# A change to a kernel

A Trainium2 kernel in raw Bass. Each change is traced through the code before it is run; then its result is given, and at the end why.

## The inputs

The reference program's inputs, by name, type and shape:

~~~text
x: float32 [8, 256, 128]
ctx_1024: float32 [8, 512, 128]
g_xattn: float32 [1]
g_ffn: float32 [1]
L0_xattn_ln_gamma: float32 [128]
L0_xattn_ln_beta: float32 [128]
L0_xattn_w_q: float32 [128, 1024]
L0_xattn_w_kv: float32 [128, 2048]
L0_xattn_w_out: float32 [1024, 128]
L0_xattn_b_out: float32 [128]
L0_xattn_gate: float32 [1]
L0_ffn_gate_w: float32 [128, 8]
L0_ffn_w1: float32 [8, 128, 512]
L0_ffn_w2: float32 [8, 512, 128]
~~~

## The kernel

This version passes the check below. Parts that the changes do not touch are left out, as marked.

~~~python
from contextlib import ExitStack
import concourse.bass as bass
from concourse import mybir
F32 = mybir.dt.float32
F32R = mybir.dt.float32r
F16 = mybir.dt.float16
BF16 = mybir.dt.bfloat16
U32 = mybir.dt.uint32
ALU = mybir.AluOpType
ACT = mybir.ActivationFunctionType
AX = mybir.AxisListType
P = 128
def gated_block(nc, x, ctx_1024, g_xattn, g_ffn, ln_gamma, ln_beta, w_q, w_kv, w_out, b_out, gate,
                gate_w, w1, w2, out):
    B, SQ, D = x.shape
    SK = ctx_1024.shape[1]
    INNER = w_q.shape[1]
    DH = 64
    H = INNER // DH
    PAIRS = H // 2
    QT = SQ // P
    KT = SK // P
    TT = B * QT
    E, _, F = w1.shape
    FT = F // P
    CAP = 160
    SLOTS = E * CAP
    ST_TILES = SLOTS // P
    SCALE = float(DH) ** -0.5
    EPS = 1e-5
    KQ = SK + SQ
    H_KHI, H_QHI, H_KLO, H_QLO = 0, SK, KQ, KQ + SK
    HLW = 2 * KQ
    LIFT = 7.0
    AHEAD = 2
    DROPPED = 4096.0
    ROW = 2 * D + 2
    R_X, R_ID, R_PROB = D, 2 * D, 2 * D + 1
    table = nc.dram_tensor("experts_table", (SLOTS, ROW), F32).ap()
    with ExitStack() as ctx:
        def sb(name, shape, dt):
            return ctx.enter_context(nc.sbuf_tensor(name, shape, dt))
        def pb(name, shape, dt=F32):
            return ctx.enter_context(nc.psum_tensor(name, shape, dt))
# ... lines 45 to 52 stand in the diff
        w_hi = sb("w_hi", [P, 3 * INNER], F32R)
        w_lo = sb("w_lo", [P, 3 * INNER], F32R)
        wo = sb("wo", [P, PAIRS, D], F32)
        bo = sb("bo", [P, D], F32)
        X1 = sb("X1", [P, TT, D], F32)
        ctx_raw = sb("ctx_raw", [P, KT, D], F32)
# ... lines 59 to 68 left out
        MX = sb("MX", [P, 2, QT, 2], F32)
        NB = sb("NB", [P, 2, QT, 2], F32)
# ... lines 71 to 74 left out
        mv = sb("mv", [P, TT, 2], F32)
        vv = sb("vv", [P, TT], F32)
        rstd = sb("rstd", [P, TT], F32)
        mhalf = sb("mhalf", [P, TT], F32)
        gw = sb("gw", [P, E], F32)
        row = sb("row", [P, QT, ROW], F32)
# ... lines 81 to 87 stand in the diff
        prob1 = sb("prob1", [P, QT], F32)
        cand = sb("cand", [P, QT, E], F32)
        winners = sb("winners", [P, QT, E], F32)
        iota_e = sb("iota_e", [P, QT, E], F32)
        first = sb("first", [P, QT], F32)
        hot_padded = sb("hot_padded", [P, QT + 3, E], BF16)
        hot = hot_padded[:, 2:2 + QT, :]
        tri = sb("tri", [P, P], BF16)
        ones_bf = sb("ones_bf", [P, P], BF16)
        taken = sb("taken", [P, E], F32)
        rank = sb("rank", [P, QT, E], F32)
# ... lines 99 to 104 stand in the diff
        empty = sb("empty", [P, ST_TILES], F32)
        target = sb("target", [P, ST_TILES], U32)
        w1s = sb("w1s", [P, E, F], F32)
        xT_hi = sb("xT_hi", [P, 2, SQ], F32R)
        xT_lo = sb("xT_lo", [P, 2, SQ], F32R)
        XN = sb("XN", [P, QT, D], F32)
        XS = sb("XS", [P, SQ], F32)
        zeros = sb("zeros", [P, SLOTS // 2 // P * ROW], F32)
        w2s = sb("w2s", [P, E, FT, D], F32)
# ... lines 114 to 116 left out
        hT = VL[:].rearrange("p k h d -> p (k h d)").bitcast(F32)[:, 0:2 * FT * CAP]\
# ... lines 118 to 121 left out
        psCD = pb("psCD", [P, 1024])
        psEF = pb("psEF", [P, 1024])
        psO = pb("psO", [P, 512])
        psX = pb("psX", [P, 512])
        ps_logits = psEF[:, 768:768 + QT * E]
        ps_ranks = psX[:, 0:(QT + 1) * E]
# ... lines 128 to 133 stand in the diff
        bo_in = sem("bo_in")
        bo_scaled = sem("bo_scaled")
        x_biased = sem("x_biased")
        ctx_in = sem("ctx_in")
        exp_w_in = sem("exp_w_in")
        w2_in = sem("w2_in")
        ident_zero = sem("ident_zero")
        ident_ready = sem("ident_ready")
        pool_consts = sem("pool_consts")
        row_consts = sem("row_consts")
        stats_done = sem("stats_done")
        mv_done = sem("mv_done")
        vv_done = sem("vv_done")
        rstd_done = sem("rstd_done")
        xn_done = sem("xn_done")
        xstats_done = sem("xstats_done")
        xmv_done = sem("xmv_done")
        xvv_done = sem("xvv_done")
        xrstd_done = sem("xrstd_done")
# ... lines 153 to 155 left out
        xt_psum = sem("xt_psum")
        xt_f32 = sem("xt_f32")
        xt_hi_done = sem("xt_hi_done")
        xt_lo_done = sem("xt_lo_done")
# ... lines 160 to 166 left out
        bias_done = sem("bias_done")
# ... lines 168 to 184 left out
        zeros_done = sem("zeros_done")
        tok_done = sem("tok_done")
        tokt_psum = sem("tokt_psum")
        tokt_done = sem("tokt_done")
        logit_psum = sem("logit_psum")
        route = sem("route")
# ... lines 191 to 196 stand in the diff
        xet_done = sem("xet_done")
        h_psum = sem("h_psum")
        h_done = sem("h_done")
        y_psum = sem("y_psum")
        y_done = sem("y_done")
        yrow_psum = sem("yrow_psum")
# ... lines 203 to 215 left out
        def is_last(b):
            return isinstance(b, int) and b == B - 1
        def is_first(b):
            return isinstance(b, int) and b == 0
# ... lines 220 to 222 left out
        def v_group(b, hp):
            if hp >= PAIRS - 2:
                return None if is_last(b) else (b + 1, 0, hp - PAIRS + 2)
            return (b, 0, hp + 2) if hp < 2 else (b, 1, hp - 2)
        OT_STEPS = {4: (0, 0), 6: (0, 1), 0: (1, 2), 2: (1, 3)}
        def ot_group(b, hp):
            if hp not in OT_STEPS or (is_first(b) and OT_STEPS[hp][0]):
# ... lines 230 to 234 left out
        CTX_STEP = 1
        VALUES_BEHIND = 2
        def next_pair(b, hp, k):
            return (b, hp + k) if hp + k < PAIRS else (b + 1, hp + k - PAIRS)
        HALF = INNER // 2
        W_PARTS = [(c, half) for half in range(2) for c in (1, 0, 2)]
        def w_cols(part):
            c, half = W_PARTS[part]
            return slice(c * INNER + half * HALF, c * INNER + (half + 1) * HALF)
        X_STATS_STEP, XN_STEP, X_STEP = 0, 1, 4
        def x_tiles(b):
            return range(b * QT, b * QT + QT)
        def x_bank(b):
            return psEF[:, 768:768 + SQ] if b else psO
        def kq_bank(j):
            return psCD if j == 1 else psEF
        def score_bank(qt):
            return psCD if qt else psAB
        V_BANKS = [psX, psO]
        psV = psEF[:, 0:512]
        FFN_BANKS = [psAB[:, 0:512], psCD[:, 0:512]]
# ... lines 256 to 262 stand in the diff
        LATE_ROWS = 3
        block = ctx.enter_context(nc.Block())
        @block.sync
        def _(sp):
            def load_w(part):
                c, half = W_PARTS[part]
                cols = slice(half * HALF, (half + 1) * HALF)
                src = w_q[:, cols] if c == 0 else w_kv[:, (c - 1) * INNER + half * HALF:(c - 1) * INNER + (half + 1) * HALF]
                sp.dma_start(wraw[:, w_cols(part)], src).then_inc(w_in[part], 16)
            sp.dma_start(X1[:, 0:QT, :], x_t[:, 0:QT, :]).then_inc(x_in, 16)
# ... lines 273 to 280 stand in the diff
            for i, g in enumerate((g_xattn, gate, g_ffn)):
                sp.dma_start(gates[:, i:i + 1], g.rearrange("(o n) -> o n", o=1).to_broadcast([P, 1])).then_inc(tgates_in, 16)
            def x1_store(b):
                sp.wait_ge(x1_done, B - 1 + QT if is_last(b) else b + 1)
                sp.dma_start(out_b[b], x_now).then_inc(x1_out, 16)
            sp.dma_start(bo[:], b_out.rearrange("(o n) -> o n", o=1).to_broadcast([P, D])).then_inc(bo_in, 16)
            sp.dma_start(wo[:], w_out.rearrange("(c p) n -> p c n", p=P)).then_inc(wo_in, 16)
            sp.dma_start(gw[:], gate_w).then_inc(exp_w_in, 16)
            sp.wait_ge(ctxt_psum, 1)
            sp.dma_start(ctx_raw[:], ctx_t[1]).then_inc(ctx_in, 16)
            sp.dma_start(w1s[:, 0, :], w1[0]).then_inc(exp_w_in, 16)
            def transpose_parts(j, qt):
                par = j % 2
                sp.wait_ge(plo_done, 2 * j + qt + 1)
                if j >= 2 and qt == 0:
                    sp.wait_ge(pv_done, j - 1)
                sp.dma_start_transpose(PT[:, par, qt].rearrange("p s h k n -> p (s h k) n"),
                                       PARTS[:, par, qt].rearrange("p s n -> p (s n)")).then_inc(pt_in[qt][par], 16)
            def batch(b):
                for j, hp in slots(b):
                    if hp == 0 and b == 1:
                        for e in range(E):
                            sp.dma_start(w2s[:, e], w2[e].rearrange("(c p) d -> p c d", p=P)).then_inc(w2_in, 16)
                    if is_first(b) and hp:
                        sp.dma_start(w1s[:, hp, :], w1[hp]).then_inc(exp_w_in, 16)
                    if hp == CTX_STEP + 1 and b + 2 < B:
                        sp.wait_ge(ctxt_psum, b + 2)
                        sp.dma_start(ctx_raw[:], ctx_t[b + 2]).then_inc(ctx_in, 16)
                    for qt in range(QT):
                        transpose_parts(j, qt)
                    if hp == MOMENTS_STEP and not is_first(b):
# ... lines 312 to 314 left out
            sp.wait_ge(scattered, 32 + 16 * TT)
            for i in range(3):
                tiles = slice(4 * i, min(4 * i + 4, ST_TILES))
                sp.dma_start(xe[:, tiles, :], table.rearrange("(t p) d -> p t d", p=P)[:, tiles, :]).then_inc(xe_in[i], 16)
            sp.wait_ge(x1_out, 16 * B)
            sp.wait_ge(out_done, 16 * ST_TILES)
        @block.gpsimd
        def _(pool):
            pool.memset(ident[:], 0.0).then_inc(ident_zero, 1)
            pool.wait_ge(ident_zero, 1)
# ... lines 325 to 335 stand in the diff
            pool.wait_ge(row_consts, 1)
            pool.wait_ge(xn_done, QT)
            pool.memset(zeros[:], 0.0).then_inc(zeros_done, 1)
            pool.memset(ones_bf[:], 1.0).then_inc(ident_zero, 1)
            pool.wait_ge(ident_zero, 2)
            pool.affine_select(out=tri[:], in_=ones_bf[:], compare_op=ALU.is_ge, fill=0.0, base=0,
                               pattern=[[1, P]], channel_multiplier=-1).then_inc(pool_consts, 1)
# ... lines 343 to 349 stand in the diff
                cs = w_cols(part)
                pool.wait_ge(w_hi_done, part + 1)
                pool.tensor_tensor(w_lo[:, cs], wraw[:, cs], w_hi[:, cs].bitcast(F32), ALU.subtract)\
                    .then_inc(w_lo_rest_done, 1)
            pool.wait_ge(zeros_done, 1)
            for i in range(2):
                half_rows = slice(i * SLOTS // 2, (i + 1) * SLOTS // 2)
# ... lines 357 to 369 stand in the diff
                                            oob_is_err=False).then_inc(scattered, 16)
            def batch(b):
                for j, hp in slots(b):
                    for qt in range(QT):
                        par = hp % 2
                        pool.wait_ge(phi_done[qt], j + 1)
                        if j >= 2:
                            pool.wait_ge(pt_in[qt][par], transposed_value(j - 2))
                        pool.tensor_tensor(PARTS[:, par, qt, 1], P32[:, par, qt], PARTS[:, par, qt, 0],
# ... lines 379 to 384 stand in the diff
                        pool.tensor_tensor(X1[:, i:i + QT, :], X1[:, i:i + QT, :],
# ... lines 386 to 391 stand in the diff
            token_rstd(B - 1)
            scatter(B - 1)
            pool.wait_ge(x1_out, 16 * B)
            pool.wait_ge(target_done, 2)
            for t in range(ST_TILES):
                pool.wait_ge(final_done, t + 1)
                pool.indirect_dma_start(out=out_rows, out_offset=bass.IndirectOffsetOnAxis(target[:, t:t + 1], 0),
                                        in_=yrows[:, t, :], in_offset=None, bounds_check=TT * P - 1,
                                        oob_is_err=False).then_inc(out_done, 16)
        @block.scalar
        def _(act):
            def split_w(part):
                cs = w_cols(part)
                act.wait_ge(w_in[part], 16)
# ... lines 406 to 417 stand in the diff
                act.wait_ge(ctxt_psum, b + 1)
                act.activation(cT_hi[:, b % 2, :], psX[:], ACT.Copy).then_inc(ctxt_hi_done, 1)
            def kq_hi(b, hp):
                j = b * PAIRS + hp
                act.wait_ge(kq_psum, j + 1)
                act.activation(HL[:, hp % 2, H_KHI:H_KHI + KQ], kq_bank(j)[:, 0:KQ], ACT.Copy).then_inc(kq_hi_done, 1)
            def v_hi(b, half, kt, bank=psV):
                n = b * 2 * KT + half * KT + kt
                act.wait_ge(v_psum, n + 1)
                act.activation(VH[:, kt, 8 * half:8 * half + 8, 0:DH],
                               bank[:].rearrange("p (h d) -> p h d", d=DH), ACT.Copy).then_inc(v_hi_done, 1)
            def tokt_copy(b, bank=psX):
                act.wait_ge(tokt_psum, b + 1)
                act.activation(tT[:], bank[:, 0:QT * P], ACT.Copy).then_inc(tokt_done, 1)
            def router_exp(b):
                act.wait_ge(route, b * ROUTE + 2)
                act.activation(lexp[:], cand[:], ACT.Exp).then_inc(lexp_done, 1)
            def ot_copy(b, i, bank=psX):
                act.wait_ge(ot_psum, b * 4 + i + 1)
                if i < 2 and not is_first(b):
                    act.wait_ge(proj_psum, b)
                act.activation(OT[:, 4 * i:4 * i + 4, :], bank[:].rearrange("p (t c) -> p t c", c=P),
                               ACT.Copy).then_inc(ot_done, 1)
            def exps(b, hp, qt):
                j = b * PAIRS + hp
                par = hp % 2
                act.wait_ge(bias_done, 2 * j + qt + 1)
                if j >= 2:
# ... lines 446 to 452 stand in the diff
                act.wait_ge(exp_done, 2 * j + 2)
                if j >= 2:
                    act.wait_ge(pt_in[1][hp % 2], transposed_value(j - 2))
# ... lines 456 to 461 stand in the diff
            kq_hi(0, 0)
            kq_hi(0, 1)
            for part in range(3, 6):
                split_w(part)
            v_hi(0, 0, 0, V_BANKS[0])
            v_hi(0, 0, 1, V_BANKS[1])
            act.wait_ge(tgates_in, 48)
            act.activation(tgates[:], gates[:], ACT.Tanh).then_inc(tgate_done, 1)
            def batch(b):
                for j, hp in slots(b):
                    if not (is_last(b) and hp + AHEAD >= PAIRS):
                        kq_hi(*next_pair(b, hp, AHEAD))
                    exps(b, hp, 0)
                    exps(b, hp, 1)
                    if ot_group(b, hp):
                        ot_copy(*ot_group(b, hp))
                    if hp == X_STEP and not is_last(b):
                        xt_hi(b + 1)
                    if hp == CTX_STEP and not is_last(b):
                        ctxt_hi(b + 1)
                    if hp == TOKT_STEP and not is_first(b):
                        tokt_copy(b - 1)
                    if v_group(b, hp):
                        v_hi(*v_group(b, hp))
                    phi_second(b, hp)
                    if hp == LOGITS_STEP and not is_first(b):
                        router_exp(b - 1)
            each_batch(batch)
            ot_copy(B - 1, 2, psEF[:, 512:1024])
            ot_copy(B - 1, 3, FFN_BANKS[0])
            tokt_copy(B - 1, FFN_BANKS[1])
            router_exp(B - 1)
            def rows_in(i):
                n = min(4, ST_TILES - 4 * i)
                act.wait_ge(xet_psum, i + 1)
                act.activation(xeT[:, 512 * i:512 * i + n * P], FFN_BANKS[i % 2][:, 0:n * P], ACT.Copy).then_inc(xet_done, 1)
            rows_in(0)
            rows_in(1)
            for e in range(E):
                if e == LATE_ROWS:
                    rows_in(2)
                for i in range(2):
# ... lines 504 to 506 left out
                    act.activation(hT[:, e % 2, 2 * i:2 * i + 2, :],
                                   psEF2[:, i, 0:2 * CAP].rearrange("p (f c) -> p f c", f=2), ACT.Relu).then_inc(h_done, 1)
        @block.vector
        def _(dve):
            def x_moments(b):
                for t in x_tiles(b):
                    dve.bn_stats(stats[:, t, :], X1[:, t, :]).then_inc(xstats_done, 1)
                for t in x_tiles(b):
                    dve.wait_ge(xstats_done, t + 1)
# ... lines 516 to 531 stand in the diff
            def xt_lo(b):
                dve.wait_ge(xt_hi_done, b + 1)
                dve.tensor_tensor(xT_lo[:, b % 2, :], XS[:], xT_hi[:, b % 2, :].bitcast(F32),
                                  ALU.subtract).then_inc(xt_lo_done, 1)
            def ctxt_lo(b):
                dve.wait_ge(ctxt_hi_done, b + 1)
                dve.tensor_tensor(cT_lo[:, b % 2, :], psX[:], cT_hi[:, b % 2, :].bitcast(F32), ALU.subtract).then_inc(ctxt_lo_done, 1)
            def kq_lo(b, hp):
# ... lines 540 to 542 left out
                dve.tensor_tensor(hl[:, H_KLO:H_KLO + KQ], kq_bank(j)[:, 0:KQ],
                                  hl[:, H_KHI:H_KHI + KQ].bitcast(F32), ALU.subtract).then_inc(kq_lo_done, 1)
            def v_lo(b, half, kt, bank=psV):
                n = b * 2 * KT + half * KT + kt
                dve.wait_ge(v_hi_done, n + 1)
                dve.tensor_tensor(VL[:, kt, 8 * half:8 * half + 8, :], bank[:].rearrange("p (h d) -> p h d", d=DH),
                                  VH[:, kt, 8 * half:8 * half + 8, 0:DH], ALU.subtract).then_inc(v_lo_done, 1)
            def row_max(b, hp, qt):
                j = b * PAIRS + hp
                par = hp % 2
                dve.wait_ge(score_psum, 2 * j + qt + 1)
# ... lines 554 to 561 stand in the diff
                if j >= 2:
                    dve.wait_ge(pt_in[0][hp % 2], transposed_value(j - 2))
                dve.tensor_copy(PARTS[:, hp % 2, 0, 0], P32[:, hp % 2, 0]).then_inc(phi_done[0], 1)
            def normalise_heads(b, hp):
                j = b * PAIRS + hp
                sums = psO[:, 0:2 * QT * (DH + 1)].rearrange("p (g d) -> p g d", d=DH + 1)
# ... lines 568 to 570 left out
                if hp % 2 == 0 and not is_first(b):
                    dve.wait_ge(ot_psum, b * 4 - 4 + hp // 2 + 1)
                o = O[:, :, P * hp:P * hp + P].rearrange("p q (h d) -> p h q d", h=2)
                dve.tensor_tensor(o, sums[:, :, 0:DH].rearrange("p (h q) d -> p h q d", h=2),
                                  rden[:, hp % 2, :].rearrange("p (h q) -> p h q", h=2).unsqueeze(3)
                                  .to_broadcast([P, 2, QT, DH]), ALU.mult).then_inc(norm_done, 1)
            def add_attention(b, banks=None):
# ... lines 578 to 580 left out
                if banks:
                    for q, bank in enumerate(banks):
                        dve.scalar_tensor_tensor(out=x_now[:, q, :], in0=bank[:, 0:D], scalar=gscale[:, 0:1],
                                                 in1=X1[:, b * QT + q, :], op0=ALU.mult, op1=ALU.add).then_inc(x1_done, 1)
                    return
                dve.scalar_tensor_tensor(out=x_now, in0=psX[:, 0:QT * D].rearrange("p (q d) -> p q d", q=QT),
                                         scalar=gscale[:, 0:1], in1=X1[:, bass.ds(b * QT, QT), :], op0=ALU.mult,
                                         op1=ALU.add).then_inc(x1_done, 1)
            def token_moments(b):
                dve.wait_ge(x1_done, B - 1 + QT if is_last(b) else b + 1)
                dve.tensor_copy(mark[:], gscale[:])
                for q in range(QT):
                    dve.bn_stats(stats[:, q, :], x_now[:, q, :]).then_inc(stats_done, 1)
                dve.wait_ge(stats_done, b * QT + QT)
                dve.tensor_copy(mark[:], gscale[:])
# ... lines 596 to 602 stand in the diff
                    dve.tensor_scalar(tok[:, q, :], x_now[:, q, :], mv[:, q, 0:1], rstd[:, q:q + 1], ALU.subtract,
                                      ALU.mult).then_inc(tok_done, 1)
            def wide(a):
                return a.unsqueeze(2).to_broadcast([P, QT, E])
            def choose(b):
                n = b * ROUTE
                lg = ps_logits.rearrange("p (t e) -> p t e", e=E)
                dve.wait_ge(logit_psum, b + 1)
# ... lines 611 to 622 stand in the diff
                ranks = ps_ranks.rearrange("p (t e) -> p t e", e=E)
# ... lines 624 to 647 stand in the diff
            split_w(0)
            ctxt_lo(0)
            xt_lo(0)
            split_w(1)
# ... lines 652 to 657 stand in the diff
                for j, hp in slots(b):
                    row_max(b, hp, 0)
# ... lines 660 to 684 stand in the diff
                        choose(b - 1)
                    if hp == RANKS_STEP and not is_first(b):
                        place(b - 1)
                    if is_first(b) and hp == BO_STEP:
                        dve.wait_ge(tgate_done, 1)
                        dve.tensor_tensor(gscale[:], tgates[:, 0:1], tgates[:, 1:2], ALU.mult).then_inc(gscale_done, 1)
                        dve.wait_ge(gscale_done, 1)
# ... lines 692 to 697 stand in the diff
            add_attention(B - 1, [psX, psEF[:, 0:512]])
            token_moments(B - 1)
            tokens(B - 1)
            choose(B - 1)
            place(B - 1)
            for i in range(3):
                dve.wait_ge(xe_in[i], 16)
            dve.tensor_scalar(empty[:], xe[:, :, R_ID], 0.0, DROPPED, ALU.is_equal, ALU.mult).then_inc(target_done, 1)
            dve.wait_ge(target_done, 1)
            dve.scalar_tensor_tensor(out=target[:], in0=xe[:, :, R_ID], scalar=-1.0, in1=empty[:], op0=ALU.add,
                                     op1=ALU.add).then_inc(target_done, 1)
            def y_rows(i):
                dve.wait_ge(yrow_psum, i + 1)
                for n in range(2):
                    t = 2 * i + n
                    dve.scalar_tensor_tensor(out=yrows[:, t, :], in0=FFN_BANKS[i % 2][:, P * n:P * n + P],
                                             scalar=xe[:, t, R_PROB:R_PROB + 1], in1=xe[:, t, R_X:R_X + D],
                                             op0=ALU.mult, op1=ALU.add).then_inc(final_done, 1)
            for e in range(E):
                dve.wait_ge(y_psum, e + 1)
                dve.tensor_copy(yT[:, e * CAP:(e + 1) * CAP], [psO, psX][e % 2][:, 0:CAP]).then_inc(y_done, 1)
# ... lines 719 to 722 left out
        def _(pe):
# ... lines 724 to 728 left out
            ef_free = []
            def wait_x(free_when):
                if x_free[0]:
                    pe.wait_ge(*x_free[0])
                x_free[0] = free_when
# ... lines 734 to 739 left out
            def k_project(b, hp):
# ... lines 741 to 743 left out
                elif j > AHEAD:
                    pe.wait_ge(kq_lo_done, j)
                    for free_when in ef_free:
                        pe.wait_ge(*free_when)
                    ef_free.clear()
# ... lines 749 to 751 left out
            def q_project(b, hp):
                q_cols = slice(P * hp, P * hp + P)
                if hp == 0:
                    pe.wait_ge(xt_lo_done, b + 1)
                matmul3(kq_bank(b * PAIRS + hp)[:, SK:KQ], w_hi[:, q_cols], w_lo[:, q_cols], xT_hi[:, b % 2, :],
                        xT_lo[:, b % 2, :])\
                    .then_inc(kq_psum, 1)
            def v_project(b, half, kt, bank=psV, behind=None):
                v_free = (v_lo_done, b * 2 * KT + half * KT + kt + 1)
                if behind is not None:
                    pe.wait_ge(kq_lo_done, min(behind + 1, B * PAIRS))
                    ef_free.append(v_free)
                elif bank is psX:
                    wait_x(v_free)
                else:
                    pe.wait_ge(xt_f32, 1)
# ... lines 768 to 771 left out
            def scores(b, hp, qt):
                j = b * PAIRS + hp
                hl = HL[:, hp % 2, :]
                if qt == 0:
# ... lines 776 to 778 left out
                if j:
                    pe.wait_ge(exp_done, 2 * j - 2 + qt + 1)
                for k, q in ((H_KHI, H_QHI), (H_KLO, H_QHI), (H_KHI, H_QLO)):
                    for h in range(2):
                        rows = slice(64 * h, 64 * h + 64)
                        last = pe.matmul(score_bank(qt)[:, SK * h:SK * h + SK], hl[rows, q + P * qt:q + P * qt + P],
                                         hl[rows, k:k + SK], start=(q == H_QHI and k == H_KHI), stop=(q == H_QLO))
                last.then_inc(score_psum, 1)
            def values(b, hp):
                j = b * PAIRS + hp
                par = hp % 2
# ... lines 790 to 795 left out
                for qt in range(QT):
                    pe.wait_ge(pt_in[qt][par], transposed_value(j))
                    for h in range(2):
                        head = 2 * hp + h
                        g = (h * QT + qt) * (DH + 1)
                        for kt in range(KT):
                            phi, plo = PT[:, par, qt, 0, h, kt, :], PT[:, par, qt, 1, h, kt, :]
# ... lines 803 to 808 left out
            def o_transposes(b, i, bank=psX):
# ... lines 810 to 812 left out
                for n in range(4):
                    pair, qt = divmod(4 * i + n, QT)
                    last = pe.transpose(bank[:, P * n:P * n + P], O[:, qt, P * pair:P * pair + P], ident[:])
                last.then_inc(ot_psum, 1)
            def tok_transposes(b, bank=psX):
                if bank is psX:
                    wait_x((tokt_done, b + 1))
                pe.wait_ge(tok_done, b * QT + QT)
                for q in range(QT):
                    last = pe.transpose(bank[:, P * q:P * q + P], tok[:, q, :], ident[:])
                last.then_inc(tokt_psum, 1)
# ... lines 824 to 830 stand in the diff
                    last = pe.matmul(ps_logits[:, E * q:E * q + E], tT[:, P * q:P * q + P], gw[:], start=True, stop=True)
# ... lines 832 to 839 stand in the diff
                last.then_inc(pos_psum, 1)
            def project_last(b, pairs):
                if not pairs[0]:
                    pe.wait_ge(*x_free[0])
                pe.wait_ge(ot_done, b * 4 + (pairs[-1] + 1) // 2)
                for qt in range(QT):
                    dst = [psX, psEF][qt][:, 0:D]
                    for pair in pairs:
                        last = pe.matmul(dst, OT[:, pair * QT + qt, :], wo[:, pair, :], start=(pair == 0),
# ... lines 849 to 851 left out
            def project(b):
# ... lines 853 to 855 left out
                for qt in range(QT):
                    dst = psX[:, D * qt:D * qt + D]
                    for pair in range(PAIRS):
                        last = pe.matmul(dst, OT[:, pair * QT + qt, :], wo[:, pair, :], start=(pair == 0),
# ... lines 860 to 862 left out
            def x_transposes(b, behind=None):
                if b:
                    pe.wait_ge(kq_lo_done, behind + 1)
                    ef_free.append((xt_f32, b + 1))
                pe.wait_ge(xn_done, b * QT + QT)
                for q in range(QT):
                    last = pe.transpose(x_bank(b)[:, P * q:P * q + P], XN[:, q, :], ident[:])
                last.then_inc(xt_psum, 1)
# ... lines 871 to 881 left out
            def batch(b):
                for j, hp in slots(b):
                    ahead = not (is_last(b) and hp + AHEAD >= PAIRS)
                    scores(b, hp, 0)
                    scores(b, hp, 1)
                    if ahead:
                        if is_first(b) and hp == 2:
# ... lines 889 to 891 left out
                    if hp == RANKS_STEP and not is_first(b):
# ... lines 893 to 895 left out
                    if hp == PROJECT_STEP and not is_first(b):
                        project(b - 1)
                    if hp == CTX_STEP and not is_last(b):
# ... lines 899 to 901 left out
                    if hp == TOKT_STEP and not is_first(b):
# ... lines 903 to 905 left out
                    if hp == X_STEP and not is_last(b):
                        x_transposes(b + 1, j + AHEAD)
                    if hp == LOGITS_STEP and not is_first(b):
                        logits(b - 1, min(j + AHEAD, B * PAIRS - 1))
                if is_last(b):
                    values(b, PAIRS - 2)
                    pe.wait_ge(kq_lo_done, B * PAIRS)
                    for free_when in ef_free:
# ... lines 914 to 923 left out
            pe.wait_ge(w2_in, 16 * E)
# ... lines 925 to 940 left out
            def up(e):
                for i in range(2):
                    if e:
                        pe.wait_ge(h_done, 2 * e - 1 + i)
                    for f in (2 * i, 2 * i + 1):
                        last = pe.matmul(psEF2[:, i, (f % 2) * CAP:(f % 2) * CAP + CAP], w1s[:, e, P * f:P * f + P],
                                         xeT[:, e * CAP:(e + 1) * CAP], start=True, stop=True)
                    last.then_inc(h_psum, 1)
            def down(e):
# ... lines 950 to 952 left out
                for f in range(FT):
                    last = pe.matmul([psO, psX][e % 2][:, 0:CAP], w2s[:, e, f, :], hT[:, e % 2, f, :],
# ... lines 955 to 958 left out
            for e in range(E):
# ... lines 960 to 965 left out
                for i in range(OUT_GROUPS - 1):
                    if ROWS_AFTER[i] == e - 2:
                        rows_out(i)
                    if ROWS_AFTER[i] == e - 1 and e == E - 1:
                        rows_out(i)
            down(E - 1)
# ... lines 972 to 976 left out
def kernel(**inputs):
# ... lines 978 to 987 left out
    for i, (shape, dtype) in enumerate(_OUTS):
# ... lines 989 to 996 left out
~~~

## The check

Each version is built for the chip and then run in the instruction-level simulator with its race detector on. The run must end, and the outputs must be finite and agree with the reference within bounds. A version can fail by a data race, a semaphore race, a deadlock, NaN or inf, wrong values, a read of memory that it has not written, or a refusal by the build. The simulator fills memory that was never written with NaN and refuses most reads of bytes that still belong to an earlier tile.

## Change 1, to the kernel above

~~~diff
--- before.py
+++ after.py
@@ -45,8 +45,12 @@
         def sem(name):
             return ctx.enter_context(nc.semaphore(name))
         ident = sb("ident", [P, P], F32)
-        gamma = sb("gamma", [P, 1], F32)
-        beta = sb("beta", [P, 1], F32)
+        norm_in = sb("norm_in", [P, 2], F32)
+        norm_q = sb("norm_q", [P, 2], F32)
+        lift2 = sb("lift2", [P, 2], F32)
+        cap1 = sb("cap1", [P, 1], F32)
+        last1 = sb("last1", [P, 1], F32)
+        dropped1 = sb("dropped1", [P, 1], F32)
         gates = sb("gates", [P, 3], F32)
         tgates = sb("tgates", [P, 3], F32)
         gscale = sb("gscale", [P, 1], F32)
@@ -81,7 +85,6 @@
         tok, x_now = row[:, :, 0:D], row[:, :, R_X:R_X + D]
         tT = sb("tT", [P, QT * P], F32)
         mark = sb("mark", [P, 1], F32)
-        pool_mark = sb("pool_mark", [P, 1], F32)
         lmax = sb("lmax", [P, QT], F32)
         lexp = sb("lexp", [P, QT, E], F32)
         lsum = sb("lsum", [P, QT], F32)
@@ -99,6 +102,8 @@
         rank_hot = sb("rank_hot", [P, QT, E], F32)
         pos = sb("pos", [P, QT], F32)
         slotf = sb("slotf", [P, QT], F32)
+        posf = sb("posf", [P, QT], F32)
+        equal = sb("equal", [P, QT, E], F32)
         over = sb("over", [P, QT], F32)
         slot_now = sb("slot_now", [P, QT], U32)
         ids = sb("ids", [P, TT], F32)
@@ -128,6 +133,7 @@
         x_in = sem("x_in")
         x_rest_in = sem("x_rest_in")
         small_in = sem("small_in")
+        norm_scaled = sem("norm_scaled")
         w_in = [sem(f"w_in{i}") for i in range(6)]
         tgates_in = sem("tgates_in")
         wo_in = sem("wo_in")
@@ -191,6 +197,7 @@
         lexp_done = sem("lexp_done")
         pos_psum = sem("pos_psum")
         slot_done = sem("slot_done")
+        id_done = sem("id_done")
         scattered = sem("scattered")
         xe_in = [sem(f"xe_in{i}") for i in range(3)]
         xet_psum = sem("xet_psum")
@@ -256,7 +263,8 @@
         psEF2 = psEF[:].rearrange("p (i n) -> p i n", i=2)
         MOMENTS_STEP, TOK_STEP, TOKT_STEP, LOGITS_STEP, RANKS_STEP = 4, 5, 5, 6, 7
         BO_STEP, BIAS_STEP = 2, 2
-        ROUTE = 16
+        ROUTE = 17
+        FULL = float(E * CAP - 1)
         OUT_GROUPS = ST_TILES // 2
         ROWS_AFTER = [-(-2 * P * (i + 1) // CAP) - 1 for i in range(OUT_GROUPS)]
         ROWS_BEFORE = [-(-(e + 1) * CAP // (4 * P)) for e in range(E)]
@@ -273,8 +281,8 @@
             sp.dma_start(ctx_raw[:], ctx_t[0]).then_inc(ctx_in, 16)
             load_w(0)
             load_w(1)
-            sp.dma_start(gamma[:], ln_gamma.rearrange("(p o) -> p o", o=1)).then_inc(small_in, 16)
-            sp.dma_start(beta[:], ln_beta.rearrange("(p o) -> p o", o=1)).then_inc(small_in, 16)
+            sp.dma_start(norm_in[:, 0:1], ln_gamma.rearrange("(p o) -> p o", o=1)).then_inc(small_in, 16)
+            sp.dma_start(norm_in[:, 1:2], ln_beta.rearrange("(p o) -> p o", o=1)).then_inc(small_in, 16)
             for part in range(2, 6):
                 load_w(part)
             sp.dma_start(X1[:, QT:TT, :], x_t[:, QT:TT, :]).then_inc(x_rest_in, 16)
@@ -325,11 +333,27 @@
             pool.affine_select(out=ident[:], in_=ident[:], compare_op=ALU.not_equal, fill=1.0, base=0,
                                pattern=[[-1, P]], channel_multiplier=1).then_inc(ident_ready, 1)
             pool.memset(mhalf[:], -0.5).then_inc(pool_consts, 1)
-            pool.wait_ge(pool_consts, 1)
+            pool.memset(lift2[:], LIFT).then_inc(pool_consts, 1)
+            pool.wait_ge(pool_consts, 2)
             def x_rstd(b):
                 ts = slice(b * QT, b * QT + QT)
-                pool.wait_ge(xvv_done, b + 1)
+                if b == 0:
+                    pool.wait_ge(xvv_done, 1)
+                else:
+                    pool.wait_ge(xmv_done, b * QT + QT)
+                    pool.tensor_scalar(vv[:, ts], mv[:, ts, 1], 1.0 + EPS, EPS * EPS, ALU.mult, ALU.add).then_inc(xvv_done, 1)
+                    pool.wait_ge(xvv_done, b + 1)
                 pool.tensor_tensor(rstd[:, ts], vv[:, ts], mhalf[:, ts], ALU.pow).then_inc(xrstd_done, 1)
+            def xn(b):
+                pool.wait_ge(xrstd_done, b + 1)
+                pool.wait_ge(xt_psum, b)
+                for q, t in enumerate(x_tiles(b)):
+                    pool.tensor_scalar(XN[:, q, :], X1[:, t, :], mv[:, t, 0:1], rstd[:, t:t + 1], ALU.subtract,
+                                       ALU.mult).then_inc(xn_done, 1)
+            def xt_lo(b):
+                pool.wait_ge(xt_hi_done, b + 1)
+                pool.tensor_tensor(xT_lo[:, b % 2, :], XS[:], xT_hi[:, b % 2, :].bitcast(F32),
+                                   ALU.subtract).then_inc(xt_lo_done, 1)
             x_rstd(0)
             pool.wait_ge(xrstd_done, 1)
             pool.memset(VH[:, :, :, DH:DH + 2], 1.0).then_inc(row_consts, 1)
@@ -343,7 +367,10 @@
             pool.iota(iota_e[:], pattern=[[0, QT], [1, E]], base=-E, channel_multiplier=0,
                       allow_small_or_imprecise_dtypes=True).then_inc(ident_zero, 1)
             pool.memset(hot_padded[:], 0.0).then_inc(pool_consts, 1)
-            pool.memset(taken[:], 0.0).then_inc(pool_consts, 1)
+            pool.memset(taken[:], FULL).then_inc(pool_consts, 1)
+            pool.memset(cap1[:], float(CAP)).then_inc(pool_consts, 1)
+            pool.memset(last1[:], FULL + CAP).then_inc(pool_consts, 1)
+            pool.memset(dropped1[:], DROPPED).then_inc(pool_consts, 1)
             pool.iota(ids[:], pattern=[[P, TT]], base=1, channel_multiplier=1,
                       allow_small_or_imprecise_dtypes=True).then_inc(ident_zero, 1)
             for part in range(3, 6):
@@ -357,13 +384,24 @@
                 pool.dma_start(table[half_rows, :].rearrange("(p t) d -> p (t d)", p=P), zeros[:])\
                     .then_inc(scattered, 16)
             def token_rstd(b):
-                pool.wait_ge(vv_done, b + 1)
+                if is_last(b):
+                    pool.wait_ge(vv_done, b + 1)
+                else:
+                    pool.wait_ge(mv_done, b * QT + QT)
+                    pool.tensor_scalar(vv[:, 0:QT], mv[:, 0:QT, 1], EPS, None, ALU.add).then_inc(vv_done, 1)
+                    pool.wait_ge(vv_done, b + 1)
                 pool.tensor_tensor(rstd[:, 0:QT], vv[:, 0:QT], mhalf[:, 0:QT], ALU.pow).then_inc(rstd_done, 1)
+            def tokens(b):
+                pool.wait_ge(rstd_done, b + 1)
+                for q in range(QT):
+                    pool.tensor_scalar(tok[:, q, :], x_now[:, q, :], mv[:, q, 0:1], rstd[:, q:q + 1], ALU.subtract,
+                                       ALU.mult).then_inc(tok_done, 1)
             def scatter(b):
                 pool.wait_ge(slot_done, b + 1)
                 pool.wait_ge(scattered, 32 + b * 16 * QT)
                 pool.wait_ge(x1_out, 16 * b + 16)
-                pool.tensor_tensor(pool_mark[:], mhalf[:, 0:1], mhalf[:, 0:1], ALU.mult)
+                pool.tensor_copy(row[:, :, R_ID], ids[:, b * QT:b * QT + QT]).then_inc(id_done, 1)
+                pool.wait_ge(id_done, b + 1)
                 for t in range(QT):
                     pool.indirect_dma_start(out=table, out_offset=bass.IndirectOffsetOnAxis(slot_now[:, t:t + 1], 0),
                                             in_=row[:, t, :], in_offset=None, bounds_check=SLOTS - 1,
@@ -379,6 +417,10 @@
                                            ALU.subtract).then_inc(plo_done, 1)
                     if hp == X_STATS_STEP and not is_last(b):
                         x_rstd(b + 1)
+                    if hp == XN_STEP and not is_last(b):
+                        xn(b + 1)
+                    if hp == X_STEP and not is_last(b):
+                        xt_lo(b + 1)
                     if hp == BIAS_STEP:
                         pool.wait_ge(bo_scaled, 1)
                         i = b * QT
@@ -386,6 +428,8 @@
                                            bo[:].unsqueeze(1).to_broadcast([P, QT, D]), ALU.add).then_inc(x_biased, 1)
                     if hp == MOMENTS_STEP and not is_first(b):
                         token_rstd(b - 1)
+                    if hp == TOK_STEP and not is_first(b):
+                        tokens(b - 1)
                     if hp == RANKS_STEP and not is_first(b):
                         scatter(b - 1)
             each_batch(batch)
@@ -406,12 +450,10 @@
                 act.activation(w_hi[:, cs], wraw[:, cs], ACT.Copy).then_inc(w_hi_done, 1)
             def xt_hi(b):
                 act.wait_ge(xt_psum, b + 1)
-                if b == 0:
-                    act.wait_ge(small_in, 32)
-                else:
+                if b:
                     act.wait_ge(xt_lo_done, b)
-                act.activation(XS[:], x_bank(b)[:, 0:SQ], ACT.Identity, bias=beta[:, 0:1],
-                               scale=gamma[:, 0:1]).then_inc(xt_f32, 1)
+                act.activation(XS[:], x_bank(b)[:, 0:SQ], ACT.Identity, bias=norm_q[:, 1:2],
+                               scale=norm_q[:, 0:1]).then_inc(xt_f32, 1)
                 act.wait_ge(xt_f32, b + 1)
                 act.activation(xT_hi[:, b % 2, :], XS[:], ACT.Copy).then_inc(xt_hi_done, 1)
             def ctxt_hi(b):
@@ -446,7 +488,7 @@
                     act.wait_ge(plo_done, 2 * j - 4 + qt + 1)
                 for h in range(2):
                     last = act.activation(P32[:, par, qt, SK * h:SK * h + SK], score_bank(qt)[:, SK * h:SK * h + SK],
-                                          ACT.Exp, bias=NB[:, par, qt, h:h + 1], scale=SCALE)
+                                          ACT.Exp, bias=NB[:, par, qt, h:h + 1])
                 last.then_inc(exp_done, 1)
             def phi_second(b, hp):
                 j = b * PAIRS + hp
@@ -456,6 +498,9 @@
                 act.activation(PARTS[:, hp % 2, 1, 0], P32[:, hp % 2, 1], ACT.Copy).then_inc(phi_done[1], 1)
             split_w(0)
             ctxt_hi(0)
+            act.wait_ge(small_in, 32)
+            act.activation(norm_q[:], norm_in[:], ACT.Copy, scale=SCALE).then_inc(norm_scaled, 1)
+            act.wait_ge(norm_scaled, 1)
             xt_hi(0)
             split_w(1)
             split_w(2)
@@ -516,16 +561,15 @@
                     dve.bn_aggr(mv[:, t, :], stats[:, t, :]).then_inc(xmv_done, 1)
                 dve.wait_ge(xmv_done, b * QT + QT)
                 ts = slice(b * QT, b * QT + QT)
-                dve.tensor_scalar(vv[:, ts], mv[:, ts, 1], 1.0 + EPS, EPS * EPS, ALU.mult, ALU.add)\
-                   .then_inc(xvv_done, 1)
+                if b == 0:
+                    dve.tensor_scalar(vv[:, ts], mv[:, ts, 1], 1.0 + EPS, EPS * EPS, ALU.mult, ALU.add)\
+                       .then_inc(xvv_done, 1)
             def split_w(part):
                 cs = w_cols(part)
                 dve.wait_ge(w_hi_done, part + 1)
                 dve.tensor_tensor(w_lo[:, cs], wraw[:, cs], w_hi[:, cs].bitcast(F32), ALU.subtract).then_inc(w_lo_done, 1)
             def xn(b):
                 dve.wait_ge(xrstd_done, b + 1)
-                if b:
-                    dve.wait_ge(xt_psum, b)
                 for q, t in enumerate(x_tiles(b)):
                     dve.tensor_scalar(XN[:, q, :], X1[:, t, :], mv[:, t, 0:1], rstd[:, t:t + 1], ALU.subtract,
                                       ALU.mult).then_inc(xn_done, 1)
@@ -554,8 +598,7 @@
                 dve.tensor_reduce(MX[:, par, qt, :], score_bank(qt)[:].rearrange("p (h n) -> p h n", h=2), AX.X, ALU.max,
                                   negate=True).then_inc(max_done, 1)
                 dve.wait_ge(max_done, 2 * j + qt + 1)
-                dve.tensor_scalar(NB[:, par, qt, :], MX[:, par, qt, :], SCALE, LIFT, ALU.mult, ALU.add)\
-                   .then_inc(bias_done, 1)
+                dve.tensor_tensor(NB[:, par, qt, :], MX[:, par, qt, :], lift2[:], ALU.add).then_inc(bias_done, 1)
             def phi_first(b, hp):
                 j = b * PAIRS + hp
                 dve.wait_ge(exp_done, 2 * j + 1)
@@ -596,7 +639,8 @@
                 for q in range(QT):
                     dve.bn_aggr(mv[:, q, :], stats[:, q, :]).then_inc(mv_done, 1)
                 dve.wait_ge(mv_done, b * QT + QT)
-                dve.tensor_scalar(vv[:, 0:QT], mv[:, 0:QT, 1], EPS, None, ALU.add).then_inc(vv_done, 1)
+                if is_last(b):
+                    dve.tensor_scalar(vv[:, 0:QT], mv[:, 0:QT, 1], EPS, None, ALU.add).then_inc(vv_done, 1)
             def tokens(b):
                 dve.wait_ge(rstd_done, b + 1)
                 for q in range(QT):
@@ -611,12 +655,12 @@
                 dve.tensor_reduce(lmax[:], lg, AX.X, ALU.max).then_inc(route, 1)
                 dve.wait_ge(route, n + 1)
                 dve.tensor_tensor(cand[:], lg, wide(lmax[:]), ALU.subtract).then_inc(route, 1)
-                dve.wait_ge(route, n + 2)
-                dve.scalar_tensor_tensor(out=winners[:], in0=cand[:], scalar=0.0, in1=iota_e[:], op0=ALU.is_equal,
-                                         op1=ALU.mult).then_inc(route, 1)
+                dve.tensor_tensor(equal[:], lg, wide(lmax[:]), ALU.is_equal).then_inc(route, 1)
                 dve.wait_ge(route, n + 3)
+                dve.tensor_tensor(winners[:], equal[:], iota_e[:], ALU.mult).then_inc(route, 1)
+                dve.wait_ge(route, n + 4)
                 dve.tensor_reduce(first[:], winners[:], AX.X, ALU.min).then_inc(route, 1)
-                dve.wait_ge(route, n + 4)
+                dve.wait_ge(route, n + 5)
                 dve.tensor_tensor(hot, iota_e[:], wide(first[:]), ALU.is_equal).then_inc(route, 1)
             def place(b):
                 n = b * ROUTE
@@ -624,24 +668,27 @@
                 dve.wait_ge(pos_psum, b + 1)
                 dve.tensor_tensor(rank[:], ranks[:, 0:QT, :], taken[:].unsqueeze(1).to_broadcast([P, QT, E]), ALU.add)\
                    .then_inc(route, 1)
-                dve.wait_ge(route, n + 6)
+                dve.wait_ge(route, n + 7)
                 dve.tensor_tensor(taken[:], ranks[:, QT, :], taken[:], ALU.add).then_inc(route, 1)
                 dve.tensor_tensor(rank_hot[:], rank[:], hot, ALU.mult).then_inc(route, 1)
                 dve.wait_ge(lexp_done, b + 1)
                 dve.tensor_reduce(lsum[:], lexp[:], AX.X, ALU.add).then_inc(route, 1)
-                dve.wait_ge(route, n + 8)
+                dve.wait_ge(route, n + 9)
                 dve.tensor_reduce(pos[:], rank_hot[:], AX.X, ALU.add).then_inc(route, 1)
-                dve.tensor_scalar(slotf[:], first[:], float(CAP), float(E * CAP - 1), ALU.mult, ALU.add).then_inc(route, 1)
-                dve.wait_ge(route, n + 9)
+                dve.tensor_tensor(slotf[:], first[:], cap1[:].to_broadcast([P, QT]), ALU.mult).then_inc(route, 1)
+                dve.wait_ge(route, n + 10)
                 dve.reciprocal(prob1[:], lsum[:]).then_inc(route, 1)
                 dve.wait_ge(route, n + 11)
-                dve.tensor_scalar(over[:], pos[:], float(CAP), DROPPED, ALU.is_gt, ALU.mult).then_inc(route, 1)
-                dve.tensor_tensor(pos[:], slotf[:], pos[:], ALU.add).then_inc(route, 1)
+                dve.tensor_tensor(over[:], pos[:], last1[:].to_broadcast([P, QT]), ALU.is_gt).then_inc(route, 1)
                 dve.wait_ge(route, n + 12)
-                dve.tensor_scalar(row[:, :, R_PROB], prob1[:], tgates[:, 2:3], None, ALU.mult).then_inc(route, 1)
-                dve.tensor_copy(row[:, :, R_ID], ids[:, bass.ds(b * QT, QT)]).then_inc(route, 1)
-                dve.wait_ge(route, n + 16)
-                dve.tensor_tensor(slot_now[:], pos[:], over[:], ALU.add).then_inc(slot_done, 1)
+                dve.tensor_tensor(posf[:], pos[:], slotf[:], ALU.add).then_inc(route, 1)
+                dve.wait_ge(route, n + 13)
+                dve.tensor_tensor(row[:, :, R_PROB], prob1[:], tgates[:, 2:3].to_broadcast([P, QT]), ALU.mult)\
+                   .then_inc(route, 1)
+                dve.wait_ge(route, n + 14)
+                dve.tensor_tensor(over[:], over[:], dropped1[:].to_broadcast([P, QT]), ALU.mult).then_inc(route, 1)
+                dve.wait_ge(route, n + 17)
+                dve.tensor_tensor(slot_now[:], posf[:], over[:], ALU.add).then_inc(slot_done, 1)
             dve.wait_ge(x_in, 16)
             x_moments(0)
             xn(0)
@@ -652,6 +699,7 @@
             split_w(2)
             kq_lo(0, 0)
             kq_lo(0, 1)
+            dve.wait_ge(pool_consts, 2)
             for kt in range(2):
                 v_lo(0, 0, kt, V_BANKS[kt])
             def batch(b):
@@ -660,25 +708,19 @@
                     row_max(b, hp, 1)
                     if not (is_last(b) and hp + AHEAD >= PAIRS):
                         kq_lo(*next_pair(b, hp, AHEAD))
-                    phi_first(b, hp)
                     if j >= VALUES_BEHIND:
                         normalise_heads(*back(b, hp, VALUES_BEHIND))
+                    phi_first(b, hp)
                     if hp == X_STATS_STEP and not is_last(b):
                         if is_first(b):
                             dve.wait_ge(x_rest_in, 16)
                         x_moments(b + 1)
-                    if hp == XN_STEP and not is_last(b):
-                        xn(b + 1)
-                    if hp == X_STEP and not is_last(b):
-                        xt_lo(b + 1)
                     if hp == CTX_STEP and not is_last(b):
                         ctxt_lo(b + 1)
                     if hp == PROJECT_STEP and not is_first(b):
                         add_attention(b - 1)
                     if hp == MOMENTS_STEP and not is_first(b):
                         token_moments(b - 1)
-                    if hp == TOK_STEP and not is_first(b):
-                        tokens(b - 1)
                     if v_group(b, hp):
                         v_lo(*v_group(b, hp))
                     if hp == LOGITS_STEP and not is_first(b):
@@ -692,6 +734,7 @@
                         dve.wait_ge(bo_in, 16)
                         dve.tensor_scalar(bo[:], bo[:], gscale[:, 0:1], None, ALU.mult).then_inc(bo_scaled, 1)
                         dve.wait_ge(ident_zero, 4)
+                        dve.wait_ge(pool_consts, 8)
             each_batch(batch)
             normalise_heads(B - 1, PAIRS - 2)
             normalise_heads(B - 1, PAIRS - 1)
@@ -824,7 +867,7 @@
             def logits(b, behind=None):
                 if behind is not None:
                     pe.wait_ge(kq_lo_done, behind + 1)
-                    ef_free.append((route, b * ROUTE + 2))
+                    ef_free.append((route, b * ROUTE + 3))
                 pe.wait_ge(tokt_done, b + 1)
                 pe.wait_ge(exp_w_in, 16 + 16 * E)
                 for q in range(QT):
@@ -832,8 +875,8 @@
                 last.then_inc(logit_psum, 1)
             def ranks(b):
                 if not is_last(b):
-                    wait_x((route, b * ROUTE + 7))
-                pe.wait_ge(route, b * ROUTE + 5)
+                    wait_x((route, b * ROUTE + 8))
+                pe.wait_ge(route, b * ROUTE + 6)
                 for i, (counts, c) in enumerate(((tri, 2), (ones_bf, 1), (ones_bf, 0))):
                     last = pe.matmul(ps_ranks, counts[:], hot_padded[:, c:c + QT + 1, :].rearrange("p t e -> p (t e)"),
                                      start=(i == 0), stop=(i == 2))
~~~

### Trace

1. Hunks in order.
- SBUF: `gamma`/`beta` become `norm_in`/`norm_q` [P,2]. `lift2`, `cap1`, `last1`, `dropped1`, `posf`, `equal` are added and `pool_mark` goes.
- Semaphores `norm_scaled` and `id_done` are added; `ROUTE` goes 16 to 17; `FULL` = E*CAP-1.
- SP: the gamma/beta loads go to the two columns of `norm_in`.
- Pool setup: memset `lift2`; new defs `xn` and `xt_lo`; `x_rstd` computes `vv` for b>0; constants are added and `taken` starts at `FULL`.
- Pool: `token_rstd` computes `vv` except for the last batch; `tokens` is new; `scatter` writes `R_ID`.
- Pool batch: calls `xn`, `xt_lo`, `tokens`.
- ACT: `norm_q` = SCALE*`norm_in`; `xt_hi` uses it; Exp loses its scale.
- DVE: `vv` writes become conditional; `NB` is one add; `choose`/`place` are rewritten; waits on `pool_consts` are added; `normalise_heads` moves before `phi_first`; three batch calls go.
- PE: route values become +3, +8, +6.

2. Scale. `xT` feeds only `q_project`, so a SCALE on gamma and beta scales the scores once. `NB` = -max + LIFT then matches Exp with scale 1. `act.wait_ge(small_in, 32)` precedes the read of `norm_in`, and `act.wait_ge(norm_scaled, 1)` precedes `xt_hi(0)`. The arithmetic agrees with the earlier version.

3. Route count. lmax 1, cand 2, equal 3, winners 4, first 5, hot 6, rank 7, taken 8, rank_hot 9, lsum 10, pos 11, slotf 12, prob1 13, over 14, posf 15, R_PROB 16, over 17. That equals `ROUTE = 17`. Waits: rank_hot needs rank, n+7; pos needs rank_hot, n+9; prob1 needs lsum, n+10; over needs pos, n+11; posf needs slotf, n+12; R_PROB needs prob1, n+13; the second over needs n+14; slot_now waits n+17. ACT's `b * ROUTE + 2` still names cand. PE frees the logits bank after equal (+3) and the ranks bank after taken (+8), and reads hot at +6. All hold.

4. Slot values. pos = count + FULL, slotf = (e-E)*CAP, and the sum is e*CAP + count - 1. The overflow test is pos > FULL+CAP, which means count > CAP. The values are small integers in fp32, hence exact.

5. `pool_consts`: mhalf 1, lift2 2, tri 3, hot_padded 4, taken 5, cap1 6, last1 7, dropped1 8. `dve.wait_ge(pool_consts, 2)` precedes the first `row_max`, and 8 is waited at batch 0, hp 2, before any `choose`. No pool constant depends on that DVE step.

6. Does moving `xn` to Pool lose an order? `pool.wait_ge(xt_psum, b)` guards XN against the earlier transposes. `xmv_done` comes from DVE after its `x_rest_in` wait, so X1 has arrived. The Pool write to XN for b=1 also follows `pool.wait_ge(xn_done, QT)`. The bias add on X1 tile b+1 comes later on Pool, behind the `xt_hi_done` wait in `xt_lo`, which follows the PE transposes that waited for `xn_done`. No race appears here.

7. `xt_lo` on Pool at hp 4 waits `xt_hi_done` b+2. ACT's `xt_hi(b+1)` at hp 4 waits `xt_psum`, whose PE transposes need `xn_done` from Pool at hp 1, and `xt_lo_done` of the previous batch. ACT reaches it before `phi_second(b, 4)` without needing anything that Pool does later in slot 4. This one is acyclic.

8. Now `tokens` on Pool. Question: who needs it in slot 5, and what does Pool need before it gets there? The steps are `MOMENTS_STEP, TOK_STEP, TOKT_STEP, ... = 4, 5, 5, ...`. Take the first trip with work, b=1. Before this, the score slots count 8 + 5 (OT_STEPS and PROJECT/RANKS steps reach 7, and heads pair up as PAIRS slots); in general j = PAIRS + 5.
- Pool, slot j: `for qt in range(QT)` first does `pool.wait_ge(phi_done[qt], j + 1)` for qt 0 and 1, writes PARTS, and only afterwards reaches `if hp == TOK_STEP and not is_first(b): tokens(b - 1)`.
- `phi_done[0]` comes from DVE's `phi_first`. `phi_done[1]` comes only from ACT's `phi_second`, once per slot, so the value j+1 needs the `phi_second` of this very slot.
- ACT, slot j: `kq_hi`, `exps` twice, perhaps `ot_copy`, then `if hp == TOKT_STEP and not is_first(b): tokt_copy(b - 1)`, then `v_hi`, and only then `phi_second(b, hp)`.
- `tokt_copy(0)` begins with `act.wait_ge(tokt_psum, 1)`.
- `tokt_psum` is incremented at the end of `tok_transposes`, which starts with `pe.wait_ge(tok_done, b * QT + QT)`, that is 2 for token batch 0 with QT = 2.
- `tok_done` for token batch 0 is now incremented only in Pool's `tokens(0)`; DVE's call in the batch was removed, and the remaining one is `tokens(B - 1)` after all batches.

9. Does anything break the ring? The PE call site at TOKT_STEP is left out, but wherever it stands, its transposes cannot complete before `tok_done` reaches 2. `tokens(0)` has no earlier call: batch 0 is excluded by `not is_first(b)`, and in batch 1 the only one is at hp 5. `phi_done[1]` stands at j after the preceding slots, one short of j+1. ACT's queue is strict FIFO, so `phi_second` cannot pass the waiting `tokt_copy`. Pool's sequencer is likewise stopped at its wait. The ring is ACT `tokt_copy` -> PE `tok_transposes` -> Pool `tokens` -> Pool's wait on `phi_done[1]` -> ACT `phi_second` behind `tokt_copy`. Formerly DVE made tok at hp 5 after only `phi_first`, needing no ACT `phi_second` of that slot, so the ring was open.

10. Does a batch 1 exist? `X1[:, QT:TT, :]`, `ctx_t[1]` and the branch `hp == 0 and b == 1` need B of at least 2, so yes.

11. Remaining places. In batch 1, `token_rstd(0)` on Pool at hp 4 waits `mv_done` 2, given by DVE at hp 4; DVE does not wait on Pool's slot 4 there in printed lines. `normalise_heads` ahead of `phi_first` uses values two slots back, which depend on older transposes. In `scatter`, the `R_ID` write waits `scattered` first and `id_done` before the DMA. The row overwrite by `tokens` is behind `mv_done`, which follows DVE's `add_attention`, whose waits are left out. Engine operands are SBUF for every new Pool instruction; none touches PSUM.

12. Weighing. No race, illegal operand or unwritten read is found in batch 0 or before slot 5 of batch 1. The ring of steps 8 and 9 is independent of timing and should stop ACT, PE and Pool there, with DVE and SP following. The forecast is a deadlock.

Verdict before the run: it deadlocks (chance of passing: 3 in 100).

### Result

The version deadlocked.

~~~text
DeadlockException: Deadlock detected!
simulate(): machine quiescent with 18 timeline(s) still parked — deadlock:
  core 0 I-1380: parked on SemWait { wait: SyncWait { sync_type: semaphore, id: 169, ant_name: Some("tokt_psum"), wait_mode: sem_ge_imm, wait_value: Some(1), wait_reg: None }, receive_overhead_ns: 8 }
  core 0 I-160: parked on SemWait { wait: SyncWait { sync_type: semaphore, id: 154, ant_name: Some("plo_done"), wait_mode: sem_ge_imm, wait_value: Some(28), wait_reg: None }, receive_overhead_ns: 0 }
  core 0 I-2639: parked on SemWait { wait: SyncWait { sync_type: semaphore, id: 156, ant_name: Some("v_hi_done"), wait_mode: sem_ge_imm, wait_value: Some(16), wait_reg: None }, receive_overhead_ns: 7 }
[cut]
~~~

## Trying a fix

Steps 8 and 9 found this ring. The message's `tokt_psum` 1 is ACT's `tokt_copy(0)`; `plo_done` 28 is SP at 2 * 13 + 1 + 1, slot PAIRS + 5. The cut list's `v_hi_done` 16 follows from ACT's stop. Pool must run `tokens` before that slot's waits.

~~~diff
--- before.py
+++ after.py
@@ -262,5 +262,5 @@
         FFN_BANKS = [psAB[:, 0:512], psCD[:, 0:512]]
         psEF2 = psEF[:].rearrange("p (i n) -> p i n", i=2)
-        MOMENTS_STEP, TOK_STEP, TOKT_STEP, LOGITS_STEP, RANKS_STEP = 4, 5, 5, 6, 7
+        MOMENTS_STEP, TOK_STEP, TOKT_STEP, LOGITS_STEP, RANKS_STEP = 4, 4, 5, 6, 7
         BO_STEP, BIAS_STEP = 2, 2
         ROUTE = 17
~~~

Pool now calls `tokens(b - 1)` right after `token_rstd(b - 1)` in slot 4, where its inputs are already awaited, so `tok_done` needs no `phi_second` of slot 5. The semaphore counts stay the same. The risks are a left-out user of `TOK_STEP` and a fault in the rewritten routing or the last batch, which the deadlock hid. The recounted route waits hold, so a pass is likely. Chance of passing: 85 in 100.

The patched version passed the check.

The run confirms that the ring is gone and that no second fault stood behind it in the check; it was not made on a chip. The patch cures the fault and keeps the move to Pool. It gives up running slot 5's PARTS subtraction ahead of `tokens`.

"Pool must run `tokens` before that slot's waits" is too strong: on ACT, `phi_second` ahead of `tokt_copy` would likely serve too.

## Why change 1 failed

The deciding rule is that each engine runs its own stream in order and stops at an unmet wait; the Trainium skill's page "PSUM — Partial Sum Buffer" gives the ScalarE, VectorE and GpSimdE queues as strict FIFO. Before the change, DVE made `tok` in slot 5, and no printed wait ahead of that call needed the `phi_second` of that slot. The skill's page "Debugging Trainium Hangs" lists unsatisfiable semaphore waits as a cause of hangs, so a chip would hang too (not run).

The trace in hindsight. The forecast was right, and by the real cause; steps 8 and 9 decided it. One detail of step 8 is inexact: `tok_transposes` does not start with the `tok_done` wait when its bank is `psX`, since `wait_x((tokt_done, b + 1))` stands before it, but the ring is the same. Step 9's "after only `phi_first`" is inexact too: `row_max`, `kq_lo`, `normalise_heads` and the wait on `rstd_done` also stood before that work on DVE. Its conclusion, that DVE's call needed no `phi_second` of that slot, agrees with the printed lines. Step 8's "8 + 5" assumed PAIRS = 8; the stop at j = 13 bears it out. Step 9 rested partly on the left-out PE call site, but `pe.wait_ge(tok_done, b * QT + QT)` holds wherever that call stands. That stop also shows that step 7's slot 4 exchange completed in batch 0. The failing run says nothing about the `place` arithmetic of steps 3 and 4, which the stop came before; the patched version keeps those lines and passed.

To carry over. When work moves to another engine's in-order stream, list the waits that stand before it in that stream, those of earlier slots included, and check that none needs, directly or through other engines, an instruction queued behind a wait for that work.
